# A change to a kernel

A Trainium2 kernel in raw Bass. Each change is traced through the code before it is run; then its result is given, and at the end why.

## The inputs

The reference program's inputs, by name, type and shape:

~~~text
L0_attn_a_x: float32 [4, 1024, 128]
L0_attn_a_cantor_coords: float32 [256]
L0_attn_a_Wq: float32 [128, 128]
L0_attn_a_Wk: float32 [128, 128]
L0_attn_a_Wv: float32 [128, 128]
L0_attn_a_Wo: float32 [128, 128]
L0_attn_a_bo: float32 [128]
L0_attn_b_Wq: float32 [128, 128]
L0_attn_b_bq: float32 [128]
L0_attn_b_Wk: float32 [128, 128]
L0_attn_b_bk: float32 [128]
L0_attn_b_Wv: float32 [128, 128]
L0_attn_b_bv: float32 [128]
L0_attn_b_Wo: float32 [128, 128]
L0_attn_b_bo: float32 [128]
L0_ffn_gate_w: float32 [128, 8]
L0_ffn_w1: float32 [8, 128, 512]
L0_ffn_w2: float32 [8, 512, 128]
~~~

## The kernel

This version passes the check below. Parts that the changes do not touch are left out, as marked.

~~~python
import collections
from contextlib import ExitStack
import numpy as np
import concourse.bass as bass
from concourse import mybir
F32 = mybir.dt.float32
BF16 = mybir.dt.bfloat16
U16 = mybir.dt.uint16
U32 = mybir.dt.uint32
I32 = mybir.dt.int32
ALU = mybir.AluOpType
ACT = mybir.ActivationFunctionType
AX_X = mybir.AxisListType.X
P = 128
B, S, C = 4, 1024, 128
H, D = 16, 8
J, G = 4, 4
ROWS = P // J
TB = S // P
TT = B * TB
QB = 64
NBLK = S // QB
WIN = 64
PAD = WIN // 2
EXT_A = S + 2 * PAD
KEYS_A = 2 * QB
QH = 32
KEYS_H = QH + WIN
NG = 8
KEYS_B = QB + NG
EXT_B = NBLK * KEYS_B
GLOBALS = [int(v) for v in np.linspace(0, S - 1, NG).astype(np.int64)]
E, F = 8, 512
FC = F // P
TOP = 2
CW = C + 3 * TOP
NT = TT * TOP + E - 1
NA = NT - E
PARTS = ((0, 1), (2,), (3,))
U = len(PARTS)
LOT = 3
OPEN = 33
LOTS = [(m, min(LOT, OPEN + E - m) if OPEN <= m < OPEN + E else LOT)
        for m in (*range(0, OPEN, LOT), *range(OPEN, OPEN + E, LOT), *range(OPEN + E, NT, LOT))]
NL = len(LOTS)
LOT_OF = [(i, m - first) for i, (first, n) in enumerate(LOTS) for m in range(first, first + n)]
ENDS = (0, E, 3 * E, 5 * E)
BACK = 4
# ... lines 49 to 54 stand in the diff
KCOLS = 640
TG = 1
VSTEP = 34
WINDOWS = [g * (VSTEP - D) for g in range(G)]
ONES = [24, 51, 78]
VZ = (G - 1) * VSTEP + D
NU = TB // TG
TO = 4
NO = TB // TO
DEEP = 2 * TO
BANK = 2 * G * QB
LEAD = 4
RING = 3
assert HKEYS == (HB + 1) * QB == HB * KEYS_B
assert (HB - 1) * KEYS_B + P <= KCOLS
SCALE = float(D) ** -0.5
EPS = 1e-5
MASKED = -1e30
def bf16_bits(a):
    return (np.ascontiguousarray(a, dtype=np.float32).view(np.uint32) >> 16).astype(np.uint16)
def place_of(m):
    if m < OPEN:
        return m
    return NA + m - OPEN if m < OPEN + E else m - E
def lots_until(b):
    n_tiles = TB * TOP * (b + 1) + E - 1
    return LOT_OF[max(OPEN + E, n_tiles) - 1][0]
def part_at(m):
    if OPEN <= m < OPEN + E:
        return U - 1
    for u in range(U - 1):
        rows = P * TOP * TB * (PARTS[u][-1] + 1)
        if -((E * (P - 1) - rows) // P) - (E if u else 0) > place_of(m):
            return u
    return U - 1
def constants():
# ... lines 91 to 96 left out
    for j in range(J):
        add_a[j * ROWS:j * ROWS + 2] = 1
        add_b[j * ROWS:j * ROWS + 2] = 1
        for i, pos in enumerate(GLOBALS):
# ... lines 101 to 110 left out
    before = (np.arange(P)[:, None] < np.arange(P)[None, :]).astype(np.float32)
    tile_sizes = np.tile(P * np.arange(1, 1 + 2 * TB, dtype=np.float32), (P, 1))
    opens = np.tile(NA + np.arange(E, dtype=np.float32), (P, 1))
    run_weights = np.tile(np.where(np.arange(E) < E - 1, F, -(E - 1) * F).astype(np.float32), (P, ENDS[U] // E))
# ... lines 115 to 118 left out
    each = np.arange(TT)[:, None] % BACK * TOP + np.arange(TOP)
    returns = P * (NT + 1) + BACK * TOP * (P * (np.arange(TT)[:, None, None] // BACK) + np.arange(P)) + each[:, :, None]
    returns = returns.reshape(TT * TOP, P).T
# ... lines 122 to 126 left out
BROUGHT = [*((what, e) for what in ("w1", "w2") for e in range(0, E, PIECE)), *(("zeros", at) for at in range(0, NT * CW, ZEROS))]
PAIRS = ((0, 1), (2, 3), (6, 7))
RIDE = "ride"
class Signal:
    def __init__(self, ctx, nc, name, events, by=1):
        self.sem = ctx.enter_context(nc.semaphore(name))
        self.value = {event: (i + 1) * by for i, event in enumerate(events)}
# ... lines 134 to 138 left out
    def wait_ge(self, signal, value):
        if self.reached.get(signal, 0) < value:
            self.engine.wait_ge(signal.sem, value)
            self.reached[signal] = value
def order(step):
# ... lines 144 to 153 left out
    def transfers(u):
        return [(t, i) for t in range(TB * len(PARTS[u])) for i in range(TOP)]
# ... lines 156 to 163 left out
    def attention(l, woven):
        beside = {}
        def plan(p, slot, *stages):
            beside.setdefault((p, slot), []).extend(stages)
# ... lines 168 to 204 left out
        if l == 0:
# ... lines 206 to 209 left out
            for i, what in enumerate(BROUGHT):
                plan(1 + i, "M", ("bring", *what))
# ... lines 212 to 214 left out
        for b, p in enumerate(starts):
# ... lines 216 to 218 left out
        for u in range(U - 1):
            for i, b in enumerate(PARTS[u]):
# ... lines 221 to 230 left out
            for i, n in enumerate(in_time(l, u)):
                i += u
                at, slot = p + 3 + i // 2, "EV"[i % 2]
                latest = min(at + (slot == "E"), n_tiles - 1)
                latest = ("sums" if slot == "V" else "exps", l, latest // TB, latest % TB)
                for _ in range(n):
                    plan(at, slot, ("scatter", l, u, *next(moving), latest))
        assert all(len(stages) == 1 for (p, slot), stages in beside.items() if slot == "R")
# ... lines 239 to 241 left out
        def weave(p, slot):
            tiles, n = woven.pop((p, slot), (None, 0))
            for _ in range(n):
# ... lines 245 to 269 left out
    def routes_last(l):
        late = transfers(U - 2)[sum(in_time(l, U - 2)):]
        late = [(5 + int(i * 11 / len(late)), move) for i, move in enumerate(late)]
        moves = [(m, ("scatter", l, U - 2, *move, ("first", l, m - 3))) for m, move in late]
        stages = [*measure(l, B - 1)[2:], *choose(l, U - 1, 0), *choose(l, U - 1, 1), *route(l, U - 1)]
        steps = [7, 7, 8, 8, 9, 9.9, 9.9, 10, 10.9, 10.9, 11.5, 12, 13, 13, 13.1, 14, 15, 15.5, 16.5, 16.5]
        moves += [(17 + int(.9 * i), ("scatter", l, U - 1, *move, ("first", l, 14 + int(.9 * i))))
                  for i, move in enumerate(transfers(U - 1))]
        return sorted([*zip(steps, stages), *moves], key=lambda s: s[0])
    def experts(l, beside):
# ... lines 280 to 282 left out
        for m in range(NT + 3):
# ... lines 284 to 297 left out
            if 0 <= m - 3 < NT:
                step("second", l, m - 3, bks)
# ... lines 300 to 305 left out
    tiles_a = experts(0, [*routes_last(0),
# ... lines 307 to 309 left out
                          *((done + 11 + i // 2, stage) for i, stage in enumerate(norms)),
# ... lines 311 to 321 left out
    for _ in range(done + 15 - 4):
# ... lines 323 to 325 left out
    attention(1, {**{place: (tiles_a, (i + 1) * left // len(between) - i * left // len(between))
                     for i, place in enumerate(between)},
                  (30, "V"): (tiles_b, 1), (31, "V"): (tiles_b, 3), (32, "V"): (tiles_b, 2)})
    for _ in tiles_b:
        pass
    for kind in "back", "join":
        for q in range(6, 8):
            step(kind, 1, q, None)
def banks_of(kind, key, bks):
    if kind == "turn":
        return [bks[key[-1] % 2]]
    if kind in ("keys", "queries", "values_in", "output", "gscore"):
        return [bks[0]]
    if kind in ("score", "exps"):
# ... lines 340 to 344 left out
    if kind in ("gquery", "fturn", "fold", "gturn", "gout"):
# ... lines 346 to 350 left out
    if kind in ("xturn", "second"):
# ... lines 352 to 360 left out
def build(nc, x_in, w_a, bo_a, w_b, bo_b, b_cols_in, gate_w, w1, w2, masks_in, shifts_in, table_in, out):
    with ExitStack() as ctx:
# ... lines 363 to 376 left out
        on = sb("on", [P, DEEP, P])
# ... lines 378 to 389 left out
        table = sb("table", [P, P + 1 + H + G + E + P + 2 * TB + 2 * E + ENDS[U] + 3 * E * TB + 1 + NT + TT * TOP])
# ... lines 391 to 410 left out
        topf = sb("topf", [P, 2 * TB, TOP])
# ... lines 412 to 414 left out
        wtop = sb("wtop", [P, TOP, 2 * TB, 1])
        hot = sb("hot", [P, TOP, E * 2 * TB])
# ... lines 417 to 427 left out
        ends = sb("ends", [P, ENDS[U]])
# ... lines 429 to 438 left out
        slot_f = sb("slot_f", [P, TOP, 2 * TB])
        mine = sb("mine", [P, LOT, TOP])
        picked = sb("picked", [P, LOT, 2, TOP])
        place = sb("place", [P, PLACES, LOT, 2])
        place_u = sb("place_u", [P, PLACES, LOT], U32)
        slot = sb("slot", [P, TOP, TT], U32)
        passed = sb("passed", [P, ENDS[U]])
        owner_f = sb("owner_f", [P, 2, ROWS])
        owner = sb("owner", [2 * ROWS, U, ROWS], I32)
# ... lines 448 to 454 left out
        back_dram = nc.dram_tensor("back_dram", ((NT + 1 + TOP * TT) * P, C), F32, kind="Internal").ap()
# ... lines 456 to 462 left out
        at = P + 1
        table_ap = []
        for n in (H, G, E, P, 2 * TB, E, E, ENDS[U], 2 * E * TB, E * TB, 1, NT, TT * TOP):
# ... lines 466 to 478 left out
        w2_flat = w2_sb[:].rearrange("f e k c -> f (e k c)")
        x_dram = x_in.rearrange("b (t p) c -> b p t c", p=P)
        out_dram = out.rearrange("b (t p) c -> b p t c", p=P)
        zero_parts = range(0, NT * CW, ZEROS)
        def ext_body(l, b, c):
            if l == 0:
                return ext[:, b % 2, PAD + 512 * c:PAD + 512 * c + 512].rearrange("p (n q) -> p n q", q=QB)
            return ext[:, b % 2, :].rearrange("p (n k) -> p n k", k=KEYS_B)[:, 8 * c:8 * c + 8, 0:QB]
        back_views = [v[:, q * TOP * BACK * C:(q + 1) * TOP * BACK * C].rearrange("p (t i c) -> p t i c", i=TOP, c=C)
                      for v in (pt[:].rearrange("p h j n -> p (h j n)"), qz[:].rearrange("p n g q -> p (n g q)"))
                      for q in range(4)]
        def late(a, at):
            return a[:, at * TOP * BACK * C:(at + 1) * TOP * BACK * C].rearrange("p (t i c) -> p t i c", i=TOP, c=C)
        f_flat, own_flat = fxn[:].rearrange("p t c -> p (t c)"), w1_own[:].rearrange("p n f -> p (n f)")
        late_views = [late(f_flat, 0), late(f_flat, 1), late(own_flat, 0), late(f_flat, 0)]
        def back_view(l, q):
            return back_views[q] if l or q < 4 else late_views[q - 4]
        def f_tile(b, t):
            return xn[:, t, :] if b == PARTS[1][0] else fxn[:, b % PARTS[2][0] * TB + t, :]
        def tiles_in(u):
            return TB * len(PARTS[u])
        def batch_of(u, t):
            return PARTS[u][0] + t // TB, t % TB
        def about(u):
            return xn[:, :, C:CW] if u == 1 else fxn[:, 0:tiles_in(u), C:CW]
        def of_part(u, a):
            return a[:, 0:E * tiles_in(u)].rearrange("p (n t) -> p n t", n=E)
        def open_room(u):
            return rooms[:, u - 1], first_brim if u == 1 else brims[:]
        def tile_of(half, j):
            return pt[:, half, j, :].rearrange("p (h g q) -> p h g q", g=G, q=QH)
        def bring_back(on, l, q, tiles):
            first = (NT + 1) * P + q * P * BACK * TOP
            rows_of = back_dram[first:first + P * BACK * TOP, :].rearrange("(p t i) c -> p t i c", t=BACK, i=TOP)
            return on.dma_start(back_view(l, q)[:, tiles], rows_of[:, tiles])
        def back_free(l, q):
            if l == 0 and q in (4, 5):
                return [(scattered[u], scattered[u][l]) for u in (0, 2)]
            if l == 0 and q == 6:
                bk, n = fill("first", l, NT - 1)
                return [(full[bk], n + 1)]
            if l == 0 and q == 7:
                return [(added, added["join", l, 4, TOP - 1])]
            bk, n = fill("sums", l, B - 1, TB - 1) if q < 4 else fill("exps", l, B - 1, TB - 1, j=J - 1)
            return [(full[bk], n + 1)]
        def owner_at(m):
            if OPEN <= m < OPEN + E:
                return None
            at = place_of(m)
            return owner[at // ROWS * ROWS:at // ROWS * ROWS + 1, part_at(m), at % ROWS:at % ROWS + 1]
        def part_of(l, b, blk):
            return (2 * (l * B + b) + blk // HB) % RING
        def keys_of(l, blk):
            at = blk % HB * (QB, KEYS_B)[l]
            return blk // HB, slice(at, at + (KEYS_A, KEYS_B)[l])
        def ys_place(l, m):
            return (l * NT + m) % YS
        stages, nth, fills, riding = [], {}, [0] * 8, set()
        def note(kind, *rest):
            key, bks = rest[:-1], rest[-1]
            stages.append((kind, *key))
            if bks == RIDE:
                nth[kind, key, 0] = nth[kind, key, 1] = 4, fills[4]
                riding.add((kind, key))
                return
            for j, bk in enumerate(banks_of(kind, key, bks)):
                nth[kind, key, j] = bk, fills[bk]
                fills[bk] += 1
        order(note)
        def fill(kind, *key, j=0):
            return nth[kind, key, j]
        def rides(kind, *key):
            return ((kind, key) in riding, 2 * P if (kind, key) in riding else 0)
        def read_by(kind, *key):
            if (kind, key) in riding:
# ... lines 554 to 556 left out
        def events(kind):
            return [s[1:] for s in stages if s[0] == kind]
        def signal(name, its_events, by=1):
            return Signal(ctx, nc, name, its_events, by)
# ... lines 561 to 578 left out
        got_x = [signal(f"got_x{b}", [0], 16) for b in range(B)]
        got_half = [signal(f"got_half{h}", [0], 16) for h in range(2)]
        got_table, got_cols, got_gate = signal("got_table", [0], 16), signal("got_cols", [0], 16), signal("got_gate", [0], 16)
        got_w = [signal(f"got_w_attn{l}", [0], 16) for l in range(2)]
        got_bo = [signal(f"got_bo{l}", [0], 16) for l in range(2)]
        got_w1, got_w2 = signal("got_w1", range(0, E, PIECE), 16), signal("got_w2", range(0, E, PIECE), 16)
        got_masks, got_shifts = signal("got_masks", [0], 16), signal("got_shifts", [0], 16)
        made = signal("made", ["ones", "zeros", "power", "edge", "rows", "mx"])
        blank = signal("blank", ["zeros", "ones"])
        zeroed = signal("zeroed", zero_parts, 16)
        measured = signal("measured", [(*key, what) for key in events("moments")
                                       for what in ("bn", "agg", "veps")[:2 + alone(*key)]])
        scaled = signal("scaled", [key for key in events("moments") if alone(*key)])
        centred = signal("centred", [(*key[:-1], key[-1] // 2) for key in events("norm")
                                     if key[-1] % 2 == 0 and alone(*key[:-1], 1 - key[-1] // 2)])
        normed = signal("normed", [(*key[:-1], t) for key in events("norm") for t in range(2 * key[-1], 2 * key[-1] + 2)])
        norms = [key[:-1] for key in events("norm") if key[-1] == 0]
        edged, left_edged = signal("edged", events("edges")), signal("left_edged", events("left"))
        negated = signal("negated", [(*key, what) for key in events("rows") for what in ("turned", "high", "low")])
        row_in = [signal(f"row_in{r}", [key for key in events("rows") if key[-1] % 2 == r], 128) for r in range(2)]
        bias_split = signal("bias_split", [(*key, what) for key in events("split") for what in ("high", "rest", "at0", "mid", "low", "at1", "rows")])
        halves = events("queries")
        q_laid = signal("q_laid", halves)
        divided = signal("divided", [(*key, what) for key in events("sums") for what in ("inverse", "all", "turned")])
        patched = signal("patched", events("patch"))
        folded = signal("folded", ["columns"])
        gquery = signal("gquery", events("gquery"))
        tabled = signal("tabled", ["exp"])
        gmax = signal("gmax", [(*key, what) for key in events("gmax") for what in ("max", "shift")])
        gexp = signal("gexp", events("gmax"))
        gpart = signal("gpart", events("gpart"))
        gout_done = signal("gout_done", [(*key, what) for key in events("gout") for what in ("turned", "all")])
        topped = signal("topped", [(*key, what) for key in events("gates") for what in ("top", "topi")])
        ridden = signal("ridden", [s for s in stages if (s[0], s[1:]) in riding])
        routing = signal("routing", [(*key, what) for key in events("weigh") for what in routing_events(key[1])])
        wexp_done = signal("wexp_done", events("wexp"))
        scattered = [signal(f"scattered{u}", range(2), 16 * tiles_in(u) * TOP) for u in range(U)]
        loaded = [signal(f"loaded{r}", [key for key in events("load") if key[1] % 2 == r], 16) for r in range(2)]
        tagged = signal("tagged", [(l, u) for l in range(2) for u in range(U)], TOP + 1)
        placed = signal("placed", [(*key, what) for key in events("place") for what in ("mine", "picked", "place", "rows")])
        sent = [signal(f"sent{r}", [(l, m) for l in range(2) for m in range(NT) if ys_place(l, m) == r], 16) for r in range(YS)]
        returned = [signal(f"returned{q}", [0, 1] if q < 6 else [0, "half", 1], 16) for q in range(TT // BACK)]
        w1_in = signal("w1_in", [key for key in events("own_w1") if owner_at(key[1]) is not None])
        added = signal("added", [(*s[:3], i) for s in stages if s[0] == "join" for i in range(TOP)])
        written = signal("written", [q for l, q in events("join") if l], 16)
        def last_of(lot):
            return LOTS[lot][0] + LOTS[lot][1] - 1
# ... lines 626 to 631 stand in the diff
        def every(parts):
            def step(kind, *rest):
                if kind in parts:
                    parts[kind](*rest)
            return step
        def x_ready(l, b, h, routed):
            if routed:
                bk, n = fill("output", l, b, h)
                return read(bk, n + 1)
            if l == 0:
                return got_x[b] if b else got_half[h], 16
            return added, added["join", 0, b * TB // BACK + h, TOP - 1]
        def values_read(l, b, t):
            bk, n = fill("sums", l, b, t)
            return full[bk], n + 1
        def pt_read(l, b, t):
            if t >= 2:
                return values_read(l, b, t - 2)
            if b > 0:
                return values_read(l, b - 1, TB - 2 + t)
            if l > 0:
                return values_read(0, B - 1, TB - 2 + t)
            return None
        def attention_before(l, b):
            return (l, b - 1) if b else (l - 1, B - 1) if l else None
        def group_before(l, b, u, back=1):
            at = (l * B + b) * NU + u - back
            return (at // NU // B, at // NU % B, at % NU) if at >= 0 else None
        def half_read(l, b, h):
            bk, n = fill("exps", l, b, h * TB // 2 + TB // 2 - 1, j=J - 1)
            return full[bk], n + 1
        def lay_out(on, h, pieces):
            n = 2 * HB // pieces
            for g in range(G):
                for i in range(0, 2 * HB, n):
                    ins = on.tensor_scalar(qz[:, 2 * HB * h + i:2 * HB * h + i + n, g, :],
                                           q_nat[:, i * QH:(i + n) * QH].rearrange("p (b q) -> p b q", q=QH),
                                           stack_of[:, g:g + 1], None, ALU.mult)
            return ins
        block = ctx.enter_context(nc.Block())
        def sync_program(engine):
            sp = Engine(engine)
            for h in range(2):
                tiles = slice(h * TB // 2, (h + 1) * TB // 2)
                nc.sync.dma_start(x[:, tiles, :], x_dram[0][:, tiles, :]).then_inc(got_half[h].sem, 16)
            nc.sync.dma_start(table[:], table_in).then_inc(got_table.sem, 16)
            nc.sync.dma_start(b_cols[:], b_cols_in).then_inc(got_cols.sem, 16)
            nc.sync.dma_start(w_attn[0][:], w_a.rearrange("m c e -> c m e")).then_inc(got_w[0].sem, 16)
            nc.sync.dma_start(masks[:].bitcast(U16), masks_in).then_inc(got_masks.sem, 16)
            nc.sync.dma_start(x[:, TB:2 * TB, :], x_dram[1]).then_inc(got_x[1].sem, 16)
            nc.sync.dma_start(shifts[:].bitcast(U16), shifts_in).then_inc(got_shifts.sem, 16)
            for b in range(2, B):
                nc.sync.dma_start(x[:, b * TB:(b + 1) * TB, :], x_dram[b]).then_inc(got_x[b].sem, 16)
            def rows(l, b, u, bks):
                sp.wait_ge(negated, negated[l, b, u, "low"])
                sp.wait_ge(got_shifts, 16)
                before = attention_before(l, b)
                if before:
                    e_bk, e_n = fill("exps", *before, u * TG + TG - 1, j=J - 1)
                    sp.wait_ge(full[e_bk], e_n + 1)
                columns = slice(u * TG * BANK, (u + 1) * TG * BANK)
                for part in range(2):
                    strips = shifts[part:P:ROWS, columns].rearrange("j (r n) -> j r n", n=P)
                    for i in range(P // ROWS):
                        nc.sync.dma_start(strips[:, :, i * ROWS:(i + 1) * ROWS],
                                          neg[i * ROWS:i * ROWS + 4 * J, u % 2, part, :]).then_inc(row_in[u % 2].sem, 16)
            def load(l, lot, bks):
                xs_tiles = xs_dram.rearrange("(n p) c -> p n c", p=P)
                first, n = LOTS[lot]
                for u in range(max(part_at(m) for m in range(first, first + n)) + 1):
                    sp.wait_ge(scattered[u], scattered[u][l])
                if lot >= 2:
                    sp.wait_ge(placed, placed[l, lot - 2, "picked"])
                if lot < 2 and l == 0:
                    sp.wait_ge(zeroed, zeroed[zero_parts[-1]])
                elif lot < 2:
                    bk, n_f = fill("gout", l, B - 1)
                    sp.wait_ge(full[bk], n_f + 1)
                else:
                    bk, n_f = fill("xturn", l, last_of(lot - 2))
                    sp.wait_ge(full[bk], n_f + 1)
                at = place_of(first)
                nc.sync.dma_start(xs[:, lot % 2, 0:n, :], xs_tiles[:, at:at + n, :]).then_inc(loaded[lot % 2].sem, 16)
            def back(l, q, bks):
                for what in all_gone(l, q):
                    sp.wait_ge(*what)
                for what in back_free(l, q):
                    sp.wait_ge(*what)
                split = l and q >= 6
                bring_back(nc.sync, l, q, slice(0, BACK // 2 if split else BACK)).then_inc(returned[q].sem, 16)
            def join(l, q, bks):
                if l == 0:
                    return
                b, t = q // 2, q % 2 * BACK
                sp.wait_ge(added, added["join", l, q, TOP - 1])
                nc.sync.dma_start(out_dram[b][:, t:t + BACK, :], x[:, BACK * q:BACK * q + BACK, :]).then_inc(written.sem, 16)
            order(every({"rows": rows, "load": load, "back": back, "join": join}))
            sp.wait_ge(written, written[TT // BACK - 1])
        def tensor_program(engine):
            pe = Engine(engine)
            mm, transpose = nc.tensor.matmul, nc.tensor.transpose
            def turn(l, b, c, bks):
                bk, n = fill("turn", l, b, c)
                pe.wait_ge(*read(bk, n))
                pe.wait_ge(got_table, 16)
                for t in range(4 * c, 4 * c + 4):
                    pe.wait_ge(normed, normed["a", l, b, t])
# ... lines 739 to 924 left out
            def count(l, u, bks):
                width = E * tiles_in(u)
# ... lines 927 to 929 left out
                for j, counter in enumerate((ones[:], before)):
# ... lines 931 to 964 left out
            def second(l, m, bks):
                weights = second_weights.pop((l, m))
                bk, n = fill("second", l, m)
# ... lines 968 to 975 left out
            order(every({
# ... lines 977 to 979 left out
                "count": count, "xturn": xturn, "first": first, "second": second}))
        def vector_program(engine):
# ... lines 982 to 1021 left out
            def edges(l, b, bks):
# ... lines 1023 to 1032 left out
                for i, pos in enumerate(GLOBALS):
# ... lines 1034 to 1092 left out
            def patch(l, b, k, bks):
                dve.wait_ge(gout_done, gout_done[l, b, "all"])
                dve.wait_ge(divided, divided[l, b, k * TO + TO - 1, "turned"])
                for i, pos in enumerate(GLOBALS):
# ... lines 1097 to 1175 left out
            def over_tiles(u, per_expert):
                return per_expert.broadcast_to([P, E, tiles_in(u)])
# ... lines 1178 to 1189 left out
            def weigh(l, u, bks):
                n = tiles_in(u)
                dve.wait_ge(topped, topped[l, u, n // 4 - 1, "topi"])
                copy(topf[:, 0:n], topi[:, 0:n, 0:TOP]).then_inc(routing.sem, 1)
# ... lines 1194 to 1196 left out
                for i in range(TOP):
# ... lines 1198 to 1202 left out
            def weights(l, u, bks):
                n = tiles_in(u)
# ... lines 1205 to 1210 left out
            def count(l, u, bks):
                width = E * tiles_in(u)
                ride, at = rides("count", l, u)
                for j, counts in enumerate((whole, rank)):
# ... lines 1215 to 1222 left out
            def tiles(l, u, bks):
                n, width = tiles_in(u), E * tiles_in(u)
# ... lines 1225 to 1230 left out
                if u:
                    routed(l, u - 1, "room")
                    room, _ = open_room(u)
# ... lines 1234 to 1271 left out
                    tt(jumps[:, 1, :, 0], starts[:, E:2 * E], ends[:, new.start:new.start + E], ALU.subtract).then_inc(
                        routing.sem, 1)
                else:
                    ts(past[:, :, 0], runs[:, 0:E], float(P), None, ALU.mult).then_inc(routing.sem, 1)
                    routed(l, u, "starts")
                    ts(jumps[:, 0, :, 0], starts[:, 0:E], float(P), None, ALU.mult).then_inc(routing.sem, 1)
                    tt(jumps[:, 1, :, 0], opens, ends[:, new], ALU.subtract).then_inc(routing.sem, 1)
            def spots(l, u, bks):
                ranks = of_part(u, rank)
                beyond0, beyond1 = (of_part(u, beyond[:, j]) for j in range(2)) if u else (None, of_part(u, hit))
                routed(l, u, "rank2", "past")
                if u:
                    room, _ = open_room(u)
                    tt(beyond0, ranks, over_tiles(u, room.rearrange("p (n o) -> p n o", o=1)), ALU.is_ge).then_inc(routing.sem, 1)
                    routed(l, u, "over1", "jump1")
                    tt(beyond0, beyond0, over_tiles(u, jumps[:, 0]), ALU.mult).then_inc(routing.sem, 1)
                tt(beyond1, ranks, over_tiles(u, past[:]), ALU.is_ge).then_inc(routing.sem, 1)
                routed(l, u, "over2", "jump2")
                tt(beyond1, beyond1, over_tiles(u, jumps[:, 1]), ALU.mult).then_inc(routing.sem, 1)
                tt(ranks, ranks, over_tiles(u, opened[:] if u else jumps[:, 0]), ALU.add).then_inc(routing.sem, 1)
                if u:
                    routed(l, u, "at0", "add1")
                    tt(ranks, ranks, beyond0, ALU.add).then_inc(routing.sem, 1)
                routed(l, u, "at1" if u else "at0", "add2")
                stt(out=ranks, in0=beyond1, scalar=float(P), in1=ranks, op0=ALU.mult, op1=ALU.add).then_inc(routing.sem, 1)
            def slots(l, u, bks):
                n, first = tiles_in(u), PARTS[u][0] * TB
                routed(l, u, "rank3")
                for i in range(TOP):
                    if i:
                        routed(l, u, f"slot{i - 1}")
                    tt(hit[:, 0:n * E], hot[:, i, 0:n * E], rank[:, 0:n * E], ALU.mult).then_inc(routing.sem, 1)
                    routed(l, u, f"own{i}")
                    nc.vector.reduce_sum(slot_f[:, i, 0:n], of_part(u, hit).rearrange("p n t -> p t n"), AX_X).then_inc(
                        routing.sem, 1)
                routed(l, u, f"slot{TOP - 1}")
                if l:
                    dve.wait_ge(scattered[u], scattered[u][l - 1])
                copy(slot[:, :, first:first + n], slot_f[:, :, 0:n]).then_inc(routing.sem, 1)
                tags, sign = about(u), (1.0, -1.0)[l]
                routed(l, u, "wtop1")
                copy(tags[:, :, 0:TOP], returns[:, first * TOP:(first + n) * TOP].rearrange("p (t i) -> p t i", i=TOP)).then_inc(
                    tagged.sem, 1)
                ts(tags[:, :, TOP:2 * TOP], slot_f[:, :, 0:n].rearrange("p i t -> p t i"), sign, sign, ALU.mult, ALU.add).then_inc(
                    tagged.sem, 1)
                copy(tags[:, :, 2 * TOP:], wtop[:, :, 0:n, 0].rearrange("p i t -> p t i")).then_inc(tagged.sem, 1)
            def owners(l, u, bks):
                n = ENDS[u + 1]
                stt(out=passed[:, 0:n], in0=ends[:, 0:n], scalar=own_p, in1=run_weights[:, 0:n], op0=ALU.is_le,
                    op1=ALU.mult).then_inc(routing.sem, 1)
                routed(l, u, "owner1")
                nc.vector.reduce_sum(owner_f[:, 0, 0:1], passed[:, 0:n], AX_X).then_inc(routing.sem, 1)
                routed(l, u, "owner2")
                nc.vector.transpose(owner_f[:, 1, :], owner_f[:, 0, :]).then_inc(routing.sem, 1)
                routed(l, u, "owner3")
                if l:
                    bk, n_f = fill("second", 0, NT - 1)
                    dve.wait_ge(full[bk], n_f + 1)
                copy(owner[:, u, :], owner_f[0:2 * ROWS, 1, :]).then_inc(routing.sem, 1)
            def keep(l, u, bks):
                if u == 0:
                    ts(rooms[:, 0], rest[:], -1.0, float(P), ALU.mult, ALU.add).then_inc(routing.sem, 1)
                elif u < U - 1:
                    room, brim = open_room(u)
                    new_room, new_brim = open_room(u + 1)
                    new = ENDS[u]
                    stt(out=fresh[:], in0=ends[:, new + E:new + 2 * E], scalar=float(P), in1=brim, op0=ALU.mult,
                        op1=ALU.subtract).then_inc(routing.sem, 1)
                    routed(l, u, "fresh1")
                    tt(fresh[:], fresh[:], runs[:, E:2 * E], ALU.mult).then_inc(routing.sem, 1)
                    routed(l, u, "fresh2")
                    tt(new_brim, brim, fresh[:], ALU.add).then_inc(routing.sem, 1)
                    stt(out=roomy[:, 0], in0=runs[:, E:2 * E], scalar=float(P), in1=rest[:], op0=ALU.mult,
                        op1=ALU.subtract).then_inc(routing.sem, 1)
                    tt(roomy[:, 1], more[:], of_part(u, upto)[:, :, TB - 1], ALU.subtract).then_inc(routing.sem, 1)
                    routed(l, u, "room2")
                    tt(new_room, roomy[:, 0], roomy[:, 1], ALU.add).then_inc(routing.sem, 1)
            def place_(l, lot, bks):
# ... lines 1350 to 1352 left out
                tags = xs[:, r, 0:n, C:CW].rearrange("p n (k i) -> p n k i", i=TOP)
                stt(out=mine[:, 0:n], in0=tags[:, :, 1, :], scalar=(1.0, -1.0)[l], in1=own_slots[:, first:first + n].rearrange(
                    "p (n o) -> p n o", o=1).broadcast_to([P, n, TOP]), op0=ALU.mult, op1=ALU.is_equal).then_inc(placed.sem, 1)
# ... lines 1356 to 1361 left out
                if before >= 0:
                    was, n_was = LOTS[before % NL]
                    for m in range(was, was + n_was):
                        dve.wait_ge(*gone(before // NL, m))
# ... lines 1366 to 1379 left out
            def second(l, m, bks):
                bk, n = fill("second", l, m)
                dve.wait_ge(full[bk], n + 1)
                lot, at = LOT_OF[m]
                if l * NT + m >= YS:
                    dve.wait_ge(*gone(*divmod(l * NT + m - YS, NT)))
# ... lines 1386 to 1388 left out
            def join(l, q, bks):
                dve.wait_ge(returned[q], returned[q][l])
                own = x[:, BACK * q:BACK * (q + 1), :]
                for i in range(TOP):
# ... lines 1393 to 1395 left out
            order(every({
                "moments": moments, "norm": norm, "left": left, "edges": edges, "queries": queries, "score": score, "score2": score2, "rows": rows,
                "sums": sums, "patch": patch, "output": output, "tint": tint, "fold": fold, "split": split, "gquery": gquery_, "gmax": gmax_,
                "gpart": gpart_, "gout": gout_, "gates": gates, "tops": tops, "weigh": weigh, "weights": weights, "count": count, "tiles": tiles,
                "runs": runs_, "spots": spots, "slots": slots, "owners": owners, "keep": keep, "own_w1": own_w1,
                "place": place_, "second": second, "join": join}))
        def scalar_program(engine):
            act = Engine(engine)
            copy, activation = nc.scalar.copy, nc.scalar.activation
            nc.scalar.dma_start(b_nat[:, 0, :], bo_a.broadcast_to([P, C])).then_inc(got_bo[0].sem, 16)
            nc.scalar.dma_start(gate[:], gate_w).then_inc(got_gate.sem, 16)
            nc.scalar.dma_start(w_attn[1][:], w_b.rearrange("m c e -> c m e")).then_inc(got_w[1].sem, 16)
            nc.scalar.dma_start(b_nat[:, 1, :], bo_b.broadcast_to([P, C])).then_inc(got_bo[1].sem, 16)
            act.wait_ge(made, made["ones"])
            activation(wexp[:, 0:1, 0], ones[:, 0:1], ACT.Exp)
            def table_(bks):
                activation(gs[:, 0:1], ones[:, 0:1], ACT.Exp).then_inc(tabled.sem, 1)
            def bring(what, at, bks):
                if what == "w1":
                    some = slice(at, at + PIECE)
                    nc.scalar.dma_start(w1_sb[:, some, :], w1.rearrange("e c f -> c e f")[:, some, :]).then_inc(got_w1.sem, 16)
                elif what == "w2":
                    some = slice(at, at + PIECE)
                    nc.scalar.dma_start(w2_sb[:, some], w2.rearrange("e (k f) c -> f e k c", f=P)[:, some]).then_inc(got_w2.sem, 16)
                else:
                    act.wait_ge(made, made["zeros"])
                    rows_of = xs_dram.rearrange("(p n) c -> p (n c)", p=P)
                    n = min(ZEROS, NT * CW - at)
                    nc.scalar.dma_start(rows_of[:, at:at + n], turned[:, 0:n]).then_inc(zeroed.sem, 16)
            def norm(site, l, b, h, bks):
                act.wait_ge(centred, centred[site, l, b, h // 2 if (site, l, b) == ("a", 0, 0) else 0])
                if site == "a":
                    before = attention_before(l, b)
                    if before:
                        bk, n = fill("turn", *before, TB // 4 - 1)
                        act.wait_ge(full[bk], n + 1)
                    if l:
                        act.wait_ge(scattered[1], scattered[1][l - 1])
                elif b in PARTS[1]:
                    bk, n = fill("turn", l, B - 1, TB // 4 - 1)
                    act.wait_ge(full[bk], n + 1)
                elif b in PARTS[2]:
                    act.wait_ge(scattered[0], scattered[0][l])
                elif l:
                    act.wait_ge(scattered[2], scattered[2][l - 1])
                    act.wait_ge(added, added["join", 0, 7, TOP - 1])
                for t in range(2 * h, 2 * h + 2):
                    to = xn[:, t, :] if site == "a" else f_tile(b, t)
                    activation(to[:, 0:C], x[:, b * TB + t, :], ACT.Identity, bias=shift[:, t:t + 1],
                               scale=rstd[:, t:t + 1]).then_inc(normed.sem, 1)
            def turn(l, b, c, bks):
                bk, n = fill("turn", l, b, c)
                act.wait_ge(full[bk], n + 1)
                before = (l, b - 2) if b > 1 else (l - 1, B - 2 + b) if l else None
                if before:
                    for last in (fill("queries", *before, 1), fill("values_in", *before, 1, HB // 4 - 1),
                                 *([fill("gquery", *before)] if before[0] else [])):
                        act.wait_ge(full[last[0]], last[1] + 1)
                copy(ext_body(l, b, c), bank[bk][:].rearrange("p (n q) -> p n q", q=QB)).then_inc(free[bk].sem, 1)
            def keys(l, b, h, i, bks):
                bk, n = fill("keys", l, b, h, i)
                width = (512, HKEYS - 512)[i]
                act.wait_ge(full[bk], n + 1)
                act.wait_ge(got_cols, 16)
                act.wait_ge(got_table, 16)
                before = attention_before(l, b)
                if before:
                    act.wait_ge(*half_read(*before, h))
                activation(kk[:, h, 512 * i:512 * i + width], bank[bk][:, 0:width], ACT.Identity,
                           bias=b_cols[:, 1:2] if l else no_bias).then_inc(free[bk].sem, 1)
            def queries(l, b, h, bks):
                bk, n = fill("queries", l, b, h)
                act.wait_ge(full[bk], n + 1)
                act.wait_ge(got_cols, 16)
                act.wait_ge(got_table, 16)
                before = halves[halves.index((l, b, h)) - 1] if (l, b, h) != halves[0] else None
                if before:
                    act.wait_ge(q_laid, q_laid[before])
                activation(q_nat[:], bank[bk][:], ACT.Identity, bias=b_cols[:, 0:1] if l else no_bias).then_inc(free[bk].sem, 1)
            def values_in(l, b, h, c, bks):
                n_keys, at = (KEYS_A, KEYS_B)[l], 2 * (l * B + b) + h
# ... lines 1477 to 1522 left out
            def wexp_(l, u, bks):
                n = tiles_in(u)
                act.wait_ge(routing, routing[l, u, "wdif"])
                activation(wexp[:, 0:n], wdif[:, 0:n], ACT.Exp).then_inc(wexp_done.sem, 1)
            def back(l, q, bks):
                if l == 0 or q < 6:
                    return
                for what in all_gone(l, q):
                    act.wait_ge(*what)
                for what in back_free(l, q):
                    act.wait_ge(*what)
# ... lines 1534 to 1541 left out
            def first(l, m, bks):
                bk, n = fill("first", l, m)
                act.wait_ge(full[bk], n + 1)
                if m >= 2:
                    s_bk, s_n = fill("second", l, m - 2)
# ... lines 1547 to 1553 left out
        def gpsimd_program(engine):
            pool = Engine(engine)
            nc.gpsimd.memset(vz[:].rearrange("p r n j c -> p (r n j c)"), 0.0).then_inc(blank.sem, 1)
            pool.wait_ge(blank, blank["zeros"])
            whole_vz = vz[:]
            nc.gpsimd.memset(bass.AP(whole_vz.tensor, ONES[0], [list(whole_vz.ap[0]), [VZ, RING * HB * J], [ONES[1] - ONES[0], G - 1]]),
                             1.0).then_inc(blank.sem, 1)
            def moments(site, l, b, h, bks):
                if not alone(site, l, b, h):
                    return
                part = normed_part(site, l, b)[h]
                pool.wait_ge(made, made["power"])
                pool.wait_ge(measured, measured[site, l, b, h, "veps"])
                before = norms.index((site, l, b)) - 1
                if before >= 0:
                    pool.wait_ge(normed, normed[(*norms[before], TB - 1)])
                nc.gpsimd.tensor_tensor(rstd[:, part], veps[:, part], power[:, part], ALU.pow).then_inc(scaled.sem, 1)
            def queries(l, b, h, bks):
                if (l, b, h) == halves[0]:
                    return
                bk, n = fill("queries", l, b, h)
                pool.wait_ge(*read(bk, n + 1))
                pool.wait_ge(got_table, 16)
                before = attention_before(l, b)
                if before:
                    pool.wait_ge(*half_read(*before, h))
                lay_out(nc.gpsimd, h, 2).then_inc(q_laid.sem, 1)
            def scatter(l, u, t, i, latest, bks):
                bk, n = fill(*latest)
                pool.wait_ge(full[bk], n + 1)
                b, own_t = batch_of(u, t)
                pool.wait_ge(normed, normed["f", l, b, TB - 1])
                pool.wait_ge(routing, routing[l, u, "placed"])
                pool.wait_ge(tagged, tagged[l, u])
                if l:
                    for lot in (NL - 2, NL - 1):
# ... lines 1590 to 1595 stand in the diff
            def second(l, m, bks):
# ... lines 1597 to 1602 stand in the diff
                    ys[:, ys_place(l, m), :], None).then_inc(sent[ys_place(l, m)].sem, 16)
            order(every({"moments": moments, "queries": queries, "scatter": scatter, "second": second}))
        block.sync(sync_program)
        block.tensor(tensor_program)
        block.vector(vector_program)
        block.scalar(scalar_program)
        block.gpsimd(gpsimd_program)
def kernel(**inputs):
    import concourse.bacc as bacc
    from concourse.bass_utils import run_bass_kernel_spmd
    a = {k: np.asarray(v) for k, v in inputs.items()}
    def heads(w):
        return w.reshape(*w.shape[:-1], G, J, D).swapaxes(-3, -2).reshape(w.shape)
    masks, shifts, table = constants()
    pa, pb = "L0_attn_a_", "L0_attn_b_"
    b_cols = np.zeros((C, 3), np.float32)
    for i, n in enumerate(("bq", "bk", "bv")):
        b_cols[:, i] = heads(a[pb + n])
    arrays = {
        "x_in": a[pa + "x"],
        "w_a": np.stack([heads(a[pa + n].T) for n in ("Wq", "Wk", "Wv")] + [heads(a[pa + "Wo"]).T]),
        "bo_a": a[pa + "bo"].reshape(1, C),
        "w_b": np.stack([heads(a[pb + n]) for n in ("Wq", "Wk", "Wv")] + [heads(a[pb + "Wo"].T).T]),
        "bo_b": a[pb + "bo"].reshape(1, C),
        "b_cols_in": b_cols,
        "gate_w": a["L0_ffn_gate_w"],
        "w1": a["L0_ffn_w1"],
        "w2": a["L0_ffn_w2"],
        "masks_in": masks,
        "shifts_in": shifts,
        "table_in": table,
    }
    nc = bacc.Bacc("TRN2", target_bir_lowering=False, num_devices=1)
# ... lines 1636 to 1638 left out
        args.append(nc.dram_tensor(name, arr.shape, mybir.dt.from_np(arr.dtype), kind="ExternalInput").ap())
# ... lines 1640 to 1642 left out
~~~

## The check

Each version is built for the chip and then run in the instruction-level simulator with its race detector on. The run must end, and the outputs must be finite and agree with the reference within bounds. A version can fail by a data race, a semaphore race, a deadlock, NaN or inf, wrong values, a read of memory that it has not written, or a refusal by the build. The simulator fills memory that was never written with NaN and refuses most reads of bytes that still belong to an earlier tile.

## Change 1, to the kernel above

~~~diff
--- before.py
+++ after.py
@@ -49,6 +49,7 @@
 AHEAD = 3
 YS = 6
 PLACES = 4
+FLYING = 2
 assert len(LOT_OF) == NT and OPEN % LOT == 0
 HB = NBLK // 2
 HKEYS = 576
@@ -626,6 +627,13 @@
         def gone(l, m):
             r = ys_place(l, m)
             return sent[r], sent[r][l, m]
+        moves = [s for s in stages if s[0] in ("scatter", "second")]
+        move_at = {s: i for i, s in enumerate(moves)}
+        def landed(kind, l, *key):
+            if kind == "second":
+                return gone(l, *key)
+            u, t, i, _ = key
+            return scattered[u], l * scattered[u][0] + 16 * (t * TOP + i + 1)
         def all_gone(l, q):
             last = last_of(lots_until(q // 2))
             return [gone(l, m) for m in range(last - YS + 1, last + 1)]
@@ -1590,6 +1598,9 @@
                         pool.wait_ge(loaded[lot % 2], loaded[lot % 2][0, lot])
                 pool.wait_ge(zeroed, zeroed[zero_parts[-1]])
                 at = PARTS[u][0] * TB + t
+                before = move_at["scatter", l, u, t, i, latest] - FLYING
+                if before >= 0:
+                    pool.wait_ge(*landed(*moves[before]))
                 nc.gpsimd.indirect_dma_start(
                     xs_dram, bass.IndirectOffsetOnAxis(slot[:, i, at:at + 1], 0), f_tile(b, own_t), None).then_inc(
                         scattered[u].sem, 16)
@@ -1597,6 +1608,9 @@
                 lot, at = LOT_OF[m]
                 bk, n = fill("second", l, m)
                 pool.wait_ge(placed, placed[l, lot, "rows"])
+                before = move_at["second", l, m] - FLYING
+                if before >= 0:
+                    pool.wait_ge(*landed(*moves[before]))
                 pool.wait_ge(*read(bk, n + 1))
                 nc.gpsimd.indirect_dma_start(
                     back_dram, bass.IndirectOffsetOnAxis(place_u[:, (l * NL + lot) % PLACES, at:at + 1], 0),
~~~

### Trace

1. The hunks, in order:
   - Hunk 1 adds the constant `FLYING = 2`.
   - Hunk 2 adds `moves`, `move_at` and `landed`. They use `stages`, the semaphores `scattered[u]` and (through `gone`) `sent[r]`.
   - Hunk 3 adds, in Pool's `scatter`, a wait on the move two earlier, before the indirect DMA into `xs_dram`.
   - Hunk 4 adds the same in Pool's `second`, before the indirect DMA into `back_dram`.
   - No buffer, bank or shape changes.

2. Do the keys exist? `note` does `key, bks = rest[:-1], rest[-1]` and `stages.append((kind, *key))`. A scatter stage is therefore `("scatter", l, u, t, i, latest)`, with `latest` a tuple such as `("sums", l, b, t)` or `("first", l, m)`. The lookup `move_at["scatter", l, u, t, i, latest]` builds the same tuple, and tuples hash. A second stage is `("second", l, m)`, and the lookup matches. `landed(*moves[before])` gives `kind, l, *key`. For a scatter the key has four members, which `u, t, i, _ = key` takes. For a second it has one, which goes to `gone(l, m)`. `stages` is already filled, since `order(note)` runs above. No key error.

3. Does Pool issue the moves in the order of `moves`? Its program is `order(every({... "scatter": scatter, "second": second}))`, the same generator of steps. Both kinds are handled on Pool without early return in the printed lines. So `moves[before]` is a DMA that Pool issued two moves earlier.

4. Are the scatter targets right? `scattered[u]` is `signal(..., range(2), 16 * tiles_in(u) * TOP)`. For u=0, `PARTS[0] = (0, 1)`, so there are 16 tiles, 32 DMAs, and a layer total of 512. For u=1 and u=2 there are 8 tiles, 16 DMAs, and a total of 256.
   - First DMA, u=0, l=0, t=0, i=0: target 16.
   - Middle, t=8, i=0: 16·17 = 272.
   - Last, t=15, i=1: 16·32 = 512, equal to `scattered[0][0]`.
   - Layer 1: 512+16 up to 1024, equal to `scattered[0][1]`.

   `transfers(u)` yields t outer and i inner. The plans draw from `next(moving)`. In `routes_last` the late moves of part 1 carry steps 5 to 15, those of part 2 start at 17, and `sorted` is stable. The arithmetic therefore matches the number of DMAs issued.

5. Can the new waits block for ever? Each waits on a DMA already issued from Pool, and the needed increments come from that DMA and those before it. A DMA does not wait on semaphores once issued. A target of 16·(k+1) is reached when the first k+1 have landed, and all were issued earlier in Pool's own program. No wait reaches forward, so no cycle arises from the change. Other engines are only delayed by Pool, and nothing that Pool now waits for depends on them.

6. What does a scatter wait really count? Take the first trips in layer 0, u=0, when scatters stand next to each other:
   - Move 0 issues, `then_inc(scattered[0].sem, 16)`.
   - Move 1 issues on the same semaphore, with `before = -1` and no wait.
   - Move 2 has `before = 0` and waits for `scattered[0] >= 16`.

   At that wait both move 0 and move 1 may be in flight. Does the value 16 name move 0 alone? The Trainium skill's DMA page says that a DMA's increment of 16 is made up of single increments from engines that finish independently. It also says that two DMAs in flight on one semaphore can satisfy the first one's target before the first has landed. Move 0 might have given 10 and move 1 given 6, and the wait passes.

7. Could Pool's issue order or shared queue close that? The same page says that DMAs through one engine and queue do not complete in order, and nothing orders them across the 16 engines. Pool's waits between moves 0 and 1 are on `full`, `normed`, `routing`, `tagged` and `zeroed`, and in layer 1 possibly on `loaded`. None says that move 0 has landed. Move 1 therefore has no ordering behind the completion of move 0.

8. Middle trip: a scatter with number k=16 of u=0 waits for number 14, target 16·15 = 240. The preceding wait, made by number 15, was for target 224 and was itself ambiguous. Number 15 is in flight and its increments can bring the semaphore to 240 in place of number 14's. Each adjacent triple in one part repeats this. The last, number 31, waits for target 480 while number 30 is open.

9. Did the earlier code already wait on partial values of `scattered[u]`? The printed readers are `scattered[u][l]` in `load`, `scattered[u][l - 1]` in `slots`, and `norm` and `back_free`. All use whole layer totals, 512 or 256 and their doubles. At 512 every one of the 32 DMAs must have given all its 16, since layer 1's scatters come after layer 0's totals through `slots`' wait `scattered[u][l - 1]`, then `tagged`. The partial targets are new, so the former signal definition does not cover them.

10. Are the `second` waits equally ambiguous? `sent[r]` is one semaphore per `ys_place`, with `YS = 6`. The move two before second m is m-2, in another slot than m-1. The next DMA on that slot is m+4 and its data is written only after DVE's `dve.wait_ge(*gone(*divmod(l * NT + m - YS, NT)))`, whose completion Pool's `read(bk, n + 1)` follows. Each target of `sent[r]` thus belongs to one DMA. Mixed cases, a scatter waiting on a second, use the same targets. These close.

11. Does the ambiguity damage data? The new waits protect no buffer: `xs_dram`, `back_dram`, `f_tile` and `ys` keep their former waits. Passing early merely lets more than two moves be in flight. Values would stay right, and no new data race appears. The fault concerns only what the wait can be met by, which is one of the check's failures by itself.

12. Weighing: keys, counts, order and progress all close. The `sent` targets close through the six-slot ring. The scatter targets do not: from the third scatter of part 0 on, `pool.wait_ge(scattered[0], 16)` can be met by increments of two unordered DMAs, on any schedule that keeps adjacent scatters. The remaining doubt is whether the detector orders completions of one Pool queue. The forecast is a semaphore race on `scattered0`, met at the first such wait.

Verdict before the run: it fails with a semaphore race (chance of passing: 25 in 100).

### Result

The version failed with a semaphore race.

~~~text
SemaphoreRace: Pool (I-19822) waits for semaphore $162 scattered0 >= 16, which can be met by Pool (I-19815) (incremented it to 16) and also by Pool (I-19818) (incremented it to 32): on hardware the wait may pass after either.
~~~

## Trying a fix

Step 6 found it: Pool's I-19822 is move 2's wait on `scattered0 >= 16`; I-19815 and I-19818 are moves 0 and 1, both unwaited. Each wait must count every increment already issued on its semaphore, so Pool should drain each pair before starting another.

~~~diff
--- before.py
+++ after.py
@@ -635,4 +635,9 @@
             u, t, i, _ = key
             return scattered[u], l * scattered[u][0] + 16 * (t * TOP + i + 1)
+        def limit_flying(engine, *move):
+            n = move_at[move]
+            if n % FLYING == 0:
+                for before in reversed(moves[max(n - FLYING, 0):n]):
+                    engine.wait_ge(*landed(*before))
         def all_gone(l, q):
             last = last_of(lots_until(q // 2))
@@ -1599,7 +1604,5 @@
                 pool.wait_ge(zeroed, zeroed[zero_parts[-1]])
                 at = PARTS[u][0] * TB + t
-                before = move_at["scatter", l, u, t, i, latest] - FLYING
-                if before >= 0:
-                    pool.wait_ge(*landed(*moves[before]))
+                limit_flying(pool, "scatter", l, u, t, i, latest)
                 nc.gpsimd.indirect_dma_start(
                     xs_dram, bass.IndirectOffsetOnAxis(slot[:, i, at:at + 1], 0), f_tile(b, own_t), None).then_inc(
@@ -1609,7 +1612,5 @@
                 bk, n = fill("second", l, m)
                 pool.wait_ge(placed, placed[l, lot, "rows"])
-                before = move_at["second", l, m] - FLYING
-                if before >= 0:
-                    pool.wait_ge(*landed(*moves[before]))
+                limit_flying(pool, "second", l, m)
                 pool.wait_ge(*read(bk, n + 1))
                 nc.gpsimd.indirect_dma_start(
~~~

Before every even move Pool waits for the previous two, newest first. For two scatters of one part the larger target counts all issued increments, and `reached` skips the smaller. Different semaphores are each drained too. Later increments come after the wait, so at most two moves stay in flight. All waited DMAs are already issued, so no cycle arises. The main risk is an unprinted use or a part scattered out of `transfers` order; both look unlikely. Chance of passing: 90 in 100.

The patched version passed the check.

The run confirms that the patched version passes; it was not run on a chip. It cures the race with more order than needed: an even-numbered move now waits for both moves before it, so its overlap with the last one is given up. The hunk in `second` was not tested alone. The cause's "must count every increment already issued" is too strong: an uncounted increment ordered after the counted ones is also safe.

## Why change 1 failed

The message says that the wait can be met by either of two DMAs. The Trainium skill's DMA page gives the reason: engines finish independently, so two DMAs sharing a semaphore can fill an intermediate count together. Before the change the printed waits on the `scattered` signals asked only for whole totals (512 for part 0, 256 for the others, and their doubles), which need every DMA of that part up to the end of that layer.

On a chip the wait can really pass early and the bound of two is lost. The buffers keep their former waits, so wrong values are not expected. Whether a third open DMA could do harm is not run.

The trace in hindsight. Steps 6 and 7 hold and decided it. Step 8's numbers recount: 240 and 224 around number 16, and 480 for number 31. Step 10's ring of six holds too, and the patched version keeps the `sent` targets unchanged. Step 10 names only a scatter waiting on a second; a second waiting on a scatter has the same ambiguous target wherever the move between them is a scatter of the same part. Step 4 leans on the order from `next(moving)`, and the definition of `moving` is not printed. The result settles step 12's doubt for this wait: the detector does not order the increments of two unwaited DMAs of one Pool queue on one semaphore.

To carry over. When a change adds waits on intermediate counts of a DMA semaphore, check that every increment which a wait does not count is ordered after the wait or after the increments that the wait counts; issue order on the Pool queue does not supply this.
